# A change to a kernel

A Trainium2 kernel in raw Bass. Each change is traced through the code before it is run; then its result is given, and at the end why.

## The inputs

From the reference program:

~~~python
kernel_name = 'mk_macaron_d2_jaxref_r4_6ea76e'
~~~

The reference program's inputs, by name, type and shape:

~~~text
L0_attn_x: float32 [8, 1024, 256]
L0_attn_w_qkv: float32 [256, 768]
L0_attn_w_out: float32 [256, 256]
L0_attn_b_out: float32 [256]
L0_ffn_Wr: float32 [256, 8]
L0_ffn_br: float32 [8]
L0_ffn_W_up: float32 [4, 256, 682]
L0_ffn_b_up: float32 [4, 682]
L0_ffn_W_down: float32 [8, 682, 256]
L0_ffn_b_down: float32 [8, 256]
L1_attn_ln_gamma: float32 [256]
L1_attn_ln_beta: float32 [256]
L1_attn_in_proj_w: float32 [1024, 256]
L1_attn_conv_w: float32 [512, 1, 4]
L1_attn_conv_b: float32 [512]
L1_attn_x_proj_w: float32 [96, 512]
L1_attn_dt_proj_w: float32 [512, 64]
L1_attn_dt_proj_b: float32 [512]
L1_attn_A_log: float32 [512, 16]
L1_attn_D: float32 [512]
L1_attn_out_proj_w: float32 [256, 512]
L1_ffn_W_r: float32 [256, 256]
L1_ffn_W_k: float32 [256, 256]
L1_ffn_W_v: float32 [256, 256]
L1_ffn_mu_r: float32 [256]
L1_ffn_mu_k: float32 [256]
~~~

## The kernel

This version passes the check below. Parts that the changes do not touch are left out, as marked.

~~~python
import concourse.bass as bass
from concourse import mybir
from contextlib import ExitStack
fp32 = mybir.dt.float32
bf16 = mybir.dt.bfloat16
i32 = mybir.dt.int32
ACT = mybir.ActivationFunctionType
ALU = mybir.AluOpType
AX = mybir.AxisListType
P = 128
B, L, D = 8, 1024, 256
N_TOK = B * L
LT = L // P
DH = D // P
TILES = N_TOK // P
BANK = 512
EPS = 1e-5
E, GS, F = 8, 2, 682
CAP = N_TOK // E
NG = E // GS
FT = 6
FR = F - (FT - 1) * P
ROW = D + E
def hold(eng, sem, value, passed):
    eng.wait_ge(sem, value)
    eng.sem_inc(passed, 1)
class Link:
    def __init__(self, eng, sem):
        self.eng, self.sem, self.base, self.n = eng, sem, 0, 0
# ... lines 30 to 40 left out
class Pool_:
# ... lines 42 to 48 left out
    def sb(self, name, shape, dt=fp32):
        return self.ctx.enter_context(self.nc.sbuf_tensor(f"{self.stage}_{name}", shape, dt))
    def ps(self, name, shape, dt=fp32):
        return self.ctx.enter_context(self.nc.psum_tensor(f"{self.stage}_{name}", shape, dt))
    def sem(self, name):
        self.all_sems.append(self.nc.alloc_semaphore(f"{self.stage}_{name}"))
        return self.all_sems[-1]
    def sems(self, name, n=2):
        return [self.sem(f"{name}{u}") for u in range(n)]
# ... lines 58 to 64 left out
        ins = dve.bn_aggr(mv[:, t, :], stats[:, t, :])
# ... lines 66 to 71 left out
        ins = dve.tensor_scalar(xn[:, t, :], x[:, t, :], mv[:, t, 0:1], rstd[:, t:t + 1],
                                ALU.subtract, ALU.mult)
# ... lines 74 to 82 left out
def moe(nc, tag, x_in, x_out, xn_dram, st_dram, Wr, br, Wup, bup, Wdown, bdown, consts, front=None):
# ... lines 84 to 90 left out
def moe_router(nc, tag, x_in, x_out, xn_dram, Wr, br, consts, logit, front):
    with ExitStack() as ctx:
        a = Pool_(nc, ctx, tag)
        NX, NO, NN, NPS = 5, 4, 3, 8
        ident = a.sb("ident", [P, P])
# ... lines 96 to 106 left out
        ident_loaded, wr_loaded, fills_ready = a.sem("ident_loaded"), a.sem("wr_loaded"), a.sem("fills_ready")
# ... lines 108 to 111 left out
        if front:
# ... lines 113 to 117 left out
            xb_ready, o_ready, y_ready = a.sem("xb_ready"), a.sem("o_ready"), a.sem("y_ready")
        USES = [(b, "o", k) for b in range(2) for k in range(4)] if front else []
        for b_ in range(B):
# ... lines 121 to 124 left out
        def bank(b, kind, k):
            return ps[order_of[(b, kind, k)] % NPS]
        with nc.Block() as block:
# ... lines 128 to 260 left out
            def _(dve):
                def summed(b):
                    dve.wait_ge(xb_ready, b + 1)
                    for k in range(4):
                        dve.wait_ge(o_ready, 4 * b + k + 1)
                        y = xt[b % NX][:, 2 * k:2 * k + 2, :].rearrange("p t d -> p (t d)")
                        dve.tensor_tensor(y, y, bank(b, "o", k)[:, :], ALU.add).then_inc(y_ready, 1)
# ... lines 268 to 314 left out
def moe_choose(nc, tag, xn_dram, st_dram, consts, logit, slots):
    with ExitStack() as ctx:
        a = Pool_(nc, ctx, tag)
        ident = a.sb("ident", [P, P])
# ... lines 319 to 345 left out
        lo = a.sb("lo", [P, 512], bf16)
# ... lines 347 to 355 left out
        consts_loaded = a.sem("consts_loaded")
# ... lines 357 to 360 left out
        pos_ready, posT_ready = a.sem("pos_ready"), a.sem("posT_ready")
# ... lines 362 to 364 left out
        with nc.Block() as block:
# ... lines 366 to 419 left out
            def _(dve):
# ... lines 421 to 485 left out
                for u in range(2):
                    r, v = slice(NH_ * u, NH_ * (u + 1)), slice(8 * u, 8 * (u + 1))
                    link.inc(dve.scalar_tensor_tensor(slots[r, :, :], psO[r, :, v, 1], float(P), idf[r, :, :],
# ... lines 489 to 494 stand in the diff
    with ExitStack() as ctx:
        a = Pool_(nc, ctx, tag)
        ident = a.sb("ident", [P, P])
# ... lines 498 to 503 stand in the diff
        gate = a.sb("gate", [P, NT, HT])
        y = [a.sb(f"y{u}", [P, HT, D]) for u in range(2)]
        psT = [a.ps(f"psT{k}", [P, BANK]) for k in range(2)]
        psU = [a.ps(f"psU{k}", [P, BANK]) for k in range(4)]
        psD = [a.ps(f"psD{k}", [P, BANK]) for k in range(2)]
        ident_loaded, bu_loaded, ones_ready = a.sem("ident_loaded"), a.sem("bu_loaded"), a.sem("ones_ready")
        wup_loaded, wdn_loaded = a.sems("wup_loaded", NG), a.sems("wdn_loaded", E)
        g_loaded = a.sems("g_loaded", AHEAD)
        psT_ready, gT_ready = a.sem("psT_ready"), a.sem("gT_ready")
# ... lines 513 to 530 stand in the diff
                for u in range(2):
                    pool.memset(mid[u][:, FT - 1, :], 1.0).then_inc(ones_ready, 1)
# ... lines 533 to 542 left out
                def add(n):
# ... lines 544 to 548 left out
                    for j in range(HT):
                        k = HT * u + j
                        pool.indirect_dma_start(
                            out=x_out, out_offset=bass.IndirectOffsetOnAxis(ap=slots[:, e, k:k + 1], axis=0),
                            in_=y[u][:, j, :], in_offset=None, compute_op=ALU.add).then_inc(y_added[u], 16)
                for n in range(AHEAD):
                    gather(n)
                for n in range(NT):
                    add(n)
                    if n + AHEAD < NT:
                        gather(n + AHEAD)
                for v in range(2):
                    pool.wait_ge(y_added[v], 16 * HT * E)
# ... lines 562 to 577 stand in the diff
                    u = n % 2
                    for h in range(DH):
                        dve.wait_ge(psT_ready, DH * n + h + 1)
                        dve.tensor_copy(gT[u][:, h, :], psT[h][:, :]).then_inc(gT_ready, 1)
                    dve.tensor_scalar(gate[:, n, :], g[n % AHEAD][:, :, D + n // 2], 0.5, None, ALU.mult).then_inc(gate_ready, 1)
# ... lines 583 to 601 left out
            def _(pe):
                def turn(n):
                    u = n % AHEAD
                    pe.wait_ge(g_loaded[u], 16 * HT * (n // AHEAD + 1))
                    for h in range(DH):
                        if n:
                            pe.wait_ge(gT_ready, DH * (n - 1) + h + 1)
                        for j in range(HT):
                            ins = pe.transpose(psT[h][:, j * P:(j + 1) * P], g[u][:, j, h * P:(h + 1) * P], ident[:, :])
                        ins.then_inc(psT_ready, 1)
                def up(n):
# ... lines 613 to 639 stand in the diff
                for n in range(NT):
# ... lines 641 to 654 left out
def qkv(nc, tag, x_in, qs, ks, vs, Wqkv, consts):
    with ExitStack() as ctx:
        a = Pool_(nc, ctx, tag)
        ident = a.sb("ident", [P, P])
# ... lines 659 to 675 left out
        consts_loaded, fills_ready = a.sem("consts_loaded"), a.sem("fills_ready")
# ... lines 677 to 683 left out
        with nc.Block() as block:
# ... lines 685 to 712 left out
            def _(act):
                def turned(b, k):
# ... lines 715 to 850 left out
def attention(nc, tag, qs, ks, vs, oT, rdd, consts):
    with ExitStack() as ctx:
# ... lines 853 to 870 left out
        on = [a.sb(f"on{u}", [P, L]) for u in range(2)]
# ... lines 872 to 875 left out
        consts_loaded, ones_ready = a.sem("consts_loaded"), a.sem("ones_ready")
# ... lines 877 to 903 left out
        AHEAD = 1.3
# ... lines 905 to 1143 left out
def channel_mix(nc, tag, x_in, x_out, WrT, WkT, WvT, mu, consts):
    with ExitStack() as ctx:
        a = Pool_(nc, ctx, tag)
        ident = a.sb("ident", [P, P])
# ... lines 1148 to 1151 left out
        NX, NPS = 5, 8
# ... lines 1153 to 1159 left out
        before = a.sb("before", [P, 2, DH, L])
# ... lines 1161 to 1165 left out
        xo = [a.sb(f"xo{u}", [P, LT // 2, BANK]) for u in range(2)]
# ... lines 1167 to 1176 left out
        USES = [(b, "t", k) for b in range(2) for k in range(4)]
        for b_ in range(B):
# ... lines 1179 to 1181 left out
        def bank(b, kind, k):
            return ps[order_of[(b, kind, k)] % NPS]
        with nc.Block() as block:
# ... lines 1185 to 1221 left out
            def _(act):
# ... lines 1223 to 1227 left out
                def turned(b):
# ... lines 1229 to 1375 left out
DI, NS, TAPS, DTR = 512, 16, 4, 64
IT_ = DI // P
XR = DTR + 2 * NS
EPS2 = 1e-6
DG = 32
NB = P // DG
NQ = NS // NB
UPB = IT_ * NQ * NB
def mamba_inputs(nc, tag, x_in, x_res, dd, dud, bcd, ucd, zsd, w, consts):
    with ExitStack() as ctx:
        a = Pool_(nc, ctx, tag)
        ident = a.sb("ident", [P, P])
# ... lines 1388 to 1397 left out
        NX, NCV, NPS, NDU = 3, 3, 4, 3
# ... lines 1399 to 1410 left out
        uc = [a.sb(f"uc{u}", [P, IT_, L]) for u in range(2)]
        xd = a.sb("xd", [XR, L])
        dl = [[a.sb(f"dl{u}_{j}", [P, L]) for j in range(IT_)] for u in range(2)]
        pos = [a.sb(f"pos{j}", [P, L]) for j in range(IT_)]
        du = [a.sb(f"du{u}", [P, L]) for u in range(NDU)]
        ps = [a.ps(f"ps{k}", [P, L]) for k in range(NPS)]
        consts_loaded, fills_ready = a.sem("consts_loaded"), a.sem("fills_ready")
        x_loaded, xr_stored = a.sems("x_loaded", NX), a.sem("xr_stored")
# ... lines 1419 to 1423 left out
        c0_ready, c_step, cv_ready, uc_ready = (a.sem(n) for n in ("c0_ready", "c_step", "cv_ready", "uc_ready"))
        zs_ready, xd_ready = a.sem("zs_ready"), a.sem("xd_ready")
        ab_ready, ex_ready, ln_ready, pos_ready = (a.sem(n) for n in ("ab_ready", "ex_ready", "ln_ready", "pos_ready"))
        dl_ready, du_ready = a.sem("dl_ready"), a.sem("du_ready")
        zs_stored, uc_stored, xd_stored = a.sems("zs_stored", IT_), a.sems("uc_stored"), a.sem("xd_stored")
        dl_stored, du_stored = a.sems("dl_stored"), a.sems("du_stored", NDU)
        USES = [(0, "t", 0), (0, "t", 1), (0, "u", 0)]
        for b_ in range(B):
            USES += [(b_, k, j) for k, j in (("u", 1), ("z", 0), ("u", 2), ("z", 1), ("u", 3), ("z", 2), ("z", 3))]
            if b_ + 1 < B:
                USES += [(b_ + 1, "t", 0), (b_ + 1, "t", 1)]
            USES += [(b_, "xp", 0)]
            if b_ + 1 < B:
                USES += [(b_ + 1, "u", 0)]
            USES += [(b_, "dt", j) for j in range(IT_)]
# ... lines 1439 to 1444 stand in the diff
                def load(b):
                    sp.dma_start(xt[b % NX][:, :, :], rows(x_in, b)).then_inc(x_loaded[b % NX], 16)
                def residual(b):
                    sp.wait_ge(xr_ready, b + 1)
                    sp.dma_start(rows(x_res, b), xr[:, :, :]).then_inc(xr_stored, 16)
                def deltas(b, j):
                    n = IT_ * b + j
                    sp.wait_ge(du_ready, n + 1)
                    sp.dma_start(dd[b][j * P:(j + 1) * P, :], dl[b % 2][j][:, :]).then_inc(dl_stored[b % 2], 16)
                    sp.dma_start(dud[b][j * P:(j + 1) * P, :], du[n % NDU][:, :]).then_inc(du_stored[n % NDU], 16)
                load(0)
                for dst, src in ((ident[:, :], consts["ident"]), (vec[:, :], w["vec"]),
                                 (w_in[:, :, :], w["w_in"].rearrange("(h p) e -> p h e", p=P))):
                    sp.dma_start(dst, src).then_inc(consts_loaded, 16)
                load(1)
                for dst, src in ((w_x[:, :, :], w["w_x"].rearrange("(h p) e -> p h e", p=P)), (w_dt[:, :], w["w_dt"])):
                    sp.dma_start(dst, src).then_inc(consts_loaded, 16)
# ... lines 1462 to 1494 left out
            def _(pool):
                pool.memset(neg_half[:, :], -0.5).then_inc(fills_ready, 1)
                pool.wait_ge(fills_ready, 1)
                def scales(b):
# ... lines 1499 to 1509 left out
                    pool.tensor_tensor(vr[:, :], v, r1[:, :], ALU.mult).then_inc(p_step, 1)
                    pool.tensor_scalar(one_r[b % 2][:, :], r1[:, :], 1.0, None, ALU.add).then_inc(scales_ready, 1)
                    pool.wait_ge(p_step, n + 3)
                    pool.tensor_tensor(vrr[:, :], vr[:, :], r1[:, :], ALU.mult).then_inc(p_step, 1)
                    pool.tensor_tensor(mr[b % 2][:, :], m, r1[:, :], ALU.mult).then_inc(scales_ready, 1)
                    pool.wait_ge(p_step, n + 4)
                    pool.tensor_scalar(veps2[:, :], vrr[:, :], EPS2, None, ALU.add).then_inc(p_step, 1)
                    pool.wait_ge(p_step, n + 5)
# ... lines 1518 to 1542 stand in the diff
                    if b >= 2 and h == 0:
                        act.wait_ge(z_ready, IT_ * (b - 1))
                    act.wait_ge(t_ready, DH * b + h + 1)
                    act.activation(hT[b % 2][:, h, :], ps[place(b, "t", h)][:, :], ACT.Identity,
                                   scale=gamma(h), bias=beta(h)).then_inc(hT_ready, 1)
                def tap_last(b, j):
# ... lines 1549 to 1552 left out
                    act.activation(cv[n % NCV][:, :], ps[place(b, "u", j)][:, :], ACT.Identity,
# ... lines 1554 to 1621 left out
            def _(dve):
# ... lines 1623 to 1682 left out
                for b in range(B):
# ... lines 1684 to 1694 left out
                    if b + 3 < B:
# ... lines 1696 to 1701 stand in the diff
                    b, kind, j = use
                    if kind == "u":
                        pe.wait_ge(cv_ready, IT_ * b + j + 1)
                    elif kind == "z":
                        pe.wait_ge(zs_ready, IT_ * b + j + 1)
                    elif kind == "t":
                        pe.wait_ge(hT_ready, DH * b + j + 1)
                    elif kind == "xp":
                        pe.wait_ge(xd_ready, b + 1)
                    else:
                        pe.wait_ge(pos_ready, IT_ * b + j + 1)
# ... lines 1713 to 1752 left out
def mamba_scan(nc, tag, dd, dud, bcd, yd, w_alog, consts):
# ... lines 1754 to 1758 left out
    with ExitStack() as ctx:
        a = Pool_(nc, ctx, tag)
        gsum = a.sb("gsum", [P, DG])
        ident = a.sb("ident", [P, P])
# ... lines 1763 to 1766 left out
        dlt = [a.sb(f"dlt{v}", [P, NB, L]) for v in range(2)]
        duT = [a.sb(f"duT{v}", [P, NC, P]) for v in range(2)]
        du = a.sb("du", [P, L])
        dA = [a.sb(f"dA{k}", [P, L]) for k in range(2)]
        hs = [a.sb(f"hs{k}", [P, L]) for k in range(2)]
        hc = [a.sb(f"hc{k}", [P, L]) for k in range(2 * NB)]
# ... lines 1773 to 1779 stand in the diff
        diag_ready, diag_begun = a.sem("diag_ready"), a.sem("diag_begun")
        dA_ready, dB_ready, scanned, weighed = a.sem("dA_ready"), a.sem("dB_ready"), a.sem("scanned"), a.sem("weighed")
        summed, ys_ready, ys_stored, passed = a.sem("summed"), a.sem("ys_ready"), a.sem("ys_stored"), a.sem("passed")
        SCANNED0, WEIGHED0, SUMMED0, YS0 = 4, 10, 2, 1
        BEFORE = 1
        def place(n, u):
            return n + NS if u and n < TWICE else n
        def due(n, c):
            if n < TWICE:
                return T_B + 2 + (n * NC + c) * 40 // (TWICE * NC)
            if n < 2 * NB:
# ... lines 1791 to 1794 left out
        TURN_AT = {T_B: 0, **{SU * j + T_U: j + 1 for j in range(IT_)}}
        TURNS = len(TURN_AT)
        def turn_count(t, last):
            return 2 + t - (1 if last else 0)
        def order(last):
            out = []
            for k in range(UPB):
                out.append(("unit", k))
                if k in TURN_AT and not (last and TURN_AT[k] in (0, IT_)):
                    out.append(("turn", TURN_AT[k]))
            return out
        def sequences(eng, step):
            with eng.Fori(0, B // 2 - 1) as i:
# ... lines 1808 to 1811 left out
        with nc.Block() as block:
            @block.sync
# ... lines 1814 to 1819 stand in the diff
                    sp.dma_start(dlt[j % 2][DG * k:DG * (k + 1), :, :],
                                 dd[b][j * P:(j + 1) * P, :].rearrange("(r d) t -> d r t", d=DG)).then_inc(dlt_loaded[j % 2], 16)
                def weights(b, g):
                    for k in range(NB):
                        n = NS + NB * g + k
                        sp.dma_start(ct[DG * k:DG * (k + 1), g, :],
                                     bcd[b][n:n + 1, :].to_broadcast([DG, L])).then_inc(ct_loaded[g], 16)
                def inputs(b, j, count):
                    hold(sp, turned, count, passed)
                    sp.dma_start(du[:, :], dud[b][j * P:(j + 1) * P, :]).then_inc(du_loaded, 16)
# ... lines 1830 to 1852 stand in the diff
            @block.scalar
            def _(act):
                act.wait_ge(consts_loaded, 48)
                act.activation(aneg[:, :], aneg[:, :], ACT.Exp).then_inc(a_step, 1)
                act.wait_ge(a_step, 1)
                act.mul(aneg[:, :], aneg[:, :], -1.0).then_inc(a_step, 1)
                act.sem_inc(ys_ready, YS0)
                act.sem_inc(ys_stored, 16)
                act.wait_ge(a_step, 2)
# ... lines 1862 to 1909 left out
                act.sem_inc(diag_ready, sum(n >= NB and c == NC - 1 for n, c in MADE_FIRST))
# ... lines 1911 to 1914 left out
            def _(pe):
                pe.wait_ge(consts_loaded, 48)
                pe.sem_inc(summed, SUMMED0)
                def turn_b(s, loads):
                    hold(pe, du_loaded, 16 * loads, passed)
# ... lines 1920 to 1929 stand in the diff
                    for c in range(NC):
                        for m in range(NB):
                            ins = pe.matmul(psB[s][DG * m:DG * (m + 1), c * P:(c + 1) * P],
                                            duT[j % 2][:, c, DG * r:DG * (r + 1)],
                                            diag[:, place(NB * g + m, u), c, :], start=True, stop=True)
                    ins.then_inc(dB_ready, 1)
                def sums(b, G):
                    g = G % NQ
                    pe.wait_ge(weighed, WEIGHED0 + UPB * b + NB * (G + 1))
# ... lines 1939 to 1944 left out
                    ins.then_inc(summed, 1)
                def step(b, u, last):
                    uses = order(last)
                    before = order(False)
                    for i, (kind, x) in enumerate(uses):
# ... lines 1950 to 1953 left out
                            pe.wait_ge(scanned, SCANNED0 + UPB * b - UPB * back + y + 1)
# ... lines 1955 to 1961 stand in the diff
                            pe.wait_ge(turn_copied, TURNS * b + (turn_count(j, last) + 1 if j else 2))
                        if j == 0 and q % NB == 0:
                            pe.wait_ge(diag_ready, NS * b + NB * (q // NB + 1))
                        unit(x, s, u, j)
                        G = (x - LAG_ - NB + 1) // NB
# ... lines 1967 to 1973 stand in the diff
                        pe.matmul(psY[DG * r:DG * (r + 1), c:c + BANK], gsum[:, :], hc[r][:, c:c + BANK], start=True, stop=False)
                sequences(pe, step)
                sums(B - 1, UPB // NB - 1)
            @block.vector
            def _(dve):
                dve.sem_inc(scanned, SCANNED0)
                dve.wait_ge(turn_copied, 1)
                dve.wait_ge(consts_loaded, 48)
                for n, c in MADE_FIRST:
                    if n >= NB:
# ... lines 1984 to 2009 left out
def mamba_mix(nc, tag, x_res, yd, ucd, zsd, w_outT, d_vec, x_out, WrT, WkT, WvT, mu, consts):
    with ExitStack() as ctx:
        a = Pool_(nc, ctx, tag)
        ident = a.sb("ident", [P, P])
# ... lines 2014 to 2019 left out
        NX, NPS = 4, 8
        g = [a.sb(f"g{u}", [P, IT_, L]) for u in range(2)]
        uc = [a.sb(f"uc{j}", [P, L]) for j in range(IT_)]
# ... lines 2023 to 2030 left out
        before = a.sb("before", [P, 2, DH, L])
# ... lines 2032 to 2035 left out
        y = a.sb("y", [P, LT // 2, BANK])
        xo = [a.sb(f"xo{u}", [P, LT // 2, BANK]) for u in range(2)]
        ps = [a.ps(f"ps{k}", [P, BANK]) for k in range(NPS)]
        w_loaded, mu_loaded, ident_loaded, mix_w_loaded = (a.sem(n) for n in ("w_loaded", "mu_loaded", "ident_loaded", "mix_w_loaded"))
        dv_loaded, omu_ready, fills_ready = a.sem("dv_loaded"), a.sem("omu_ready"), a.sem("fills_ready")
        g_loaded, zs_loaded = a.sems("g_loaded", IT_), a.sems("zs_loaded", IT_)
        x_loaded, xo_stored = a.sems("x_loaded", NX), a.sems("xo_stored")
        skip_ready, gated, o_ready, sum_ready = (a.sem(n) for n in ("skip_ready", "gated", "o_ready", "sum_ready"))
        bn_ready, stats_ready, veps_ready, rstd_ready = (a.sem(n) for n in ("bn_ready", "stats_ready", "veps_ready", "rstd_ready"))
        xn_ready, t_ready, xT_ready = a.sem("xn_ready"), a.sem("t_ready"), a.sem("xT_ready")
        before_ready, mix_ready = a.sem("before_ready"), a.sem("mix_ready")
# ... lines 2047 to 2059 stand in the diff
        with nc.Block() as block:
            @block.sync
            def _(sp):
                def load(b):
# ... lines 2064 to 2076 stand in the diff
                for b in range(3):
                    load(b)
                for b in range(B):
# ... lines 2080 to 2082 left out
                    sp.dma_start(rows(x_out, b), xo[b % 2][:, :, :].rearrange("p c (j d) -> p (c j) d", d=D)).then_inc(xo_stored[b % 2], 16)
                for u in range(2):
                    sp.wait_ge(xo_stored[u], 16 * (B // 2))
            @block.gpsimd
            def _(pool):
                pool.memset(neg_half[:, :], -0.5).then_inc(fills_ready, 1)
                pool.memset(xT[:, :, 0:1], 0.0).then_inc(fills_ready, 1)
                pool.wait_ge(fills_ready, 2)
                def gates(b):
                    for j in range(IT_):
                        pool.wait_ge(zs_loaded[j], 16 * (b + 1))
                        pool.wait_ge(skip_ready, IT_ * b + j + 1)
                        pool.tensor_tensor(g[b % 2][:, j, :], g[b % 2][:, j, :], zs[j][:, :], ALU.mult).then_inc(gated, 1)
                def rstds(b):
                    pool.wait_ge(stats_ready, b + 1)
                    pool.tensor_scalar(veps[:, :], mv[:, :, 1], EPS, None, ALU.add).then_inc(veps_ready, 1)
# ... lines 2099 to 2105 left out
                for b in range(B):
# ... lines 2107 to 2112 left out
                    for c in range(4):
                        pool.wait_ge(y_ready, 4 * b + c + 1)
                        pool.tensor_tensor(xo[b % 2][:, c, :], y[:, c, :],
                                           xt[b % NX][:, 2 * c:2 * c + 2, :].rearrange("p t d -> p (t d)"),
                                           ALU.add).then_inc(xo_ready, 1)
            @block.scalar
            def _(act):
                act.dma_start(dv[:, :], d_vec).then_inc(dv_loaded, 16)
                act.dma_start(w[:, :, :], w_outT.rearrange("(h p) e -> p h e", p=P)).then_inc(w_loaded, 16)
                act.dma_start(ident[:, :], consts["ident"]).then_inc(ident_loaded, 16)
                act.dma_start(mus[:, :, :].rearrange("p a h -> p (a h)"), mu).then_inc(mu_loaded, 16)
                for d_, s_ in ((wk, WkT), (wr, WrT), (wv, WvT)):
                    act.dma_start(d_[:, :, :], s_.rearrange("(h p) d -> p h d", p=P)).then_inc(mix_w_loaded, 16)
                act.wait_ge(fills_ready, 2)
                act.wait_ge(omu_ready, 1)
                def turned(b):
                    if b:
                        act.wait_ge(mix_ready, 4 * b)
                    for k in range(2 * DH):
                        h, q = k // 2, k % 2
                        act.wait_ge(t_ready, 4 * b + k + 1)
                        act.copy(xT[:, h, 1 + q * BANK:1 + (q + 1) * BANK], bank(b, "t", k)[:, :]).then_inc(xT_ready, 1)
# ... lines 2135 to 2147 left out
                for b in range(B):
# ... lines 2149 to 2156 left out
                    for c in range(4):
# ... lines 2158 to 2160 left out
                        act.activation(sg[:, c, :], bank(b, "r", c)[:, :], ACT.Sigmoid).then_inc(sg_ready, 1)
                    if b + 1 < B:
                        turned(b + 1)
                        shifted(b + 1)
            @block.vector
            def _(dve):
                dve.wait_ge(mu_loaded, 16)
                dve.tensor_scalar(omu[:, :, :], mus[:, :, :], -1.0, 1.0, ALU.mult, ALU.add).then_inc(omu_ready, 1)
                dve.wait_ge(dv_loaded, 16)
                def skips(b):
                    for j in range(IT_):
                        dve.wait_ge(g_loaded[j], 32 * (b + 1))
                        dve.scalar_tensor_tensor(g[b % 2][:, j, :], uc[j][:, :], dv[:, j:j + 1], g[b % 2][:, j, :],
                                                 ALU.mult, ALU.add).then_inc(skip_ready, 1)
                def summed(b, k):
                    if k == 0:
                        dve.wait_ge(x_loaded[b % NX], 16 * (b // NX + 1))
                        if b:
                            dve.wait_ge(stats_ready, b)
                    dve.wait_ge(o_ready, 4 * b + k + 1)
                    x = xt[b % NX][:, 2 * k:2 * k + 2, :].rearrange("p t d -> p (t d)")
                    dve.tensor_tensor(x, x, bank(b, "o", k)[:, :], ALU.add).then_inc(sum_ready, 1)
                    dve.wait_ge(sum_ready, 4 * b + k + 1)
                    for t in (2 * k, 2 * k + 1):
                        dve.bn_stats(stats[:, t, :], xt[b % NX][:, t, :]).then_inc(bn_ready, 1)
# ... lines 2186 to 2193 left out
                def normed(b):
# ... lines 2195 to 2198 left out
                    for t in range(LT):
                        dve.tensor_scalar(xn[:, t, :], xt[b % NX][:, t, :], mv[:, t, 0:1],
                                          rstd[:, t:t + 1], ALU.subtract, ALU.mult).then_inc(xn_ready, 1)
                def mixed(b, k):
# ... lines 2203 to 2206 left out
                    dve.scalar_tensor_tensor(mix[:, m, h, :], xT[:, h, 1:1 + L], mus[:, m, h:h + 1],
                                             before[:, m, h, :], ALU.mult, ALU.add).then_inc(mix_ready, 1)
                skips(0)
                for k in range(4):
# ... lines 2211 to 2227 stand in the diff
                        dve.wait_ge(sg_ready, 4 * b + c + 1)
                        dve.wait_ge(v_ready, 4 * b + c + 1)
                        dve.scalar_tensor_tensor(y[:, c, :], bank(b, "v", c)[:, :], 0.5, sg[:, c, :],
                                                 ALU.mult, ALU.mult).then_inc(y_ready, 1)
                        if b + 1 < B:
                            mixed(b + 1, c)
                        if b + 2 < B:
                            summed(b + 2, c)
# ... lines 2236 to 2238 left out
            def _(pe):
# ... lines 2240 to 2262 left out
                def by_row(dst, src, wt, c, ready):
                    for j in range(2):
                        t = 2 * c + j
                        for h in range(DH):
                            ins = pe.matmul(dst[:, j * D:(j + 1) * D], src[:, h, t * P:(t + 1) * P],
# ... lines 2268 to 2274 stand in the diff
                    if kind == "o":
                        outputs(dst, b, k)
                    elif kind == "t":
# ... lines 2278 to 2280 left out
                    elif kind == "k":
# ... lines 2282 to 2306 left out
def laid_out(inputs):
# ... lines 2308 to 2313 left out
    bu = np.zeros((NG, FT * P), np.float32)
# ... lines 2315 to 2333 left out
def build(nc, x, out, w, c):
# ... lines 2335 to 2344 left out
    dd, dud, ucd, zsd = (dram(n, [B, DI, L]) for n in ("dd", "dud", "ucd", "zsd"))
    yd = dram("yd", [1 + B, DI, L])
# ... lines 2347 to 2364 left out
        return nc.dram_tensor(name, a.shape, mybir.dt.from_np(a.dtype), kind="ExternalInput").ap()
# ... lines 2366 to 2371 left out
~~~

## The check

Each version is built for the chip and then run in the instruction-level simulator with its race detector on. The run must end, and the outputs must be finite and agree with the reference within bounds. A version can fail by a data race, a semaphore race, a deadlock, NaN or inf, wrong values, a read of memory that it has not written, or a refusal by the build. The simulator fills memory that was never written with NaN and refuses most reads of bytes that still belong to an earlier tile.

## Change 1, to the kernel above

~~~diff
--- before.py
+++ after.py
@@ -489,6 +489,7 @@
                                                       ALU.mult, ALU.add))
                 link.wait()
 def moe_ffn(nc, tag, x_out, xn_dram, Wup, bup, Wdown, bdown, consts, slots):
+    HI = 64
     HALF, HT = 512, 4
     NT = 2 * E
     AHEAD = 4
@@ -498,6 +499,8 @@
         wup = a.sb("wup", [P, NG, DH, F])
         bu = a.sb("bu", [P, NG, FT])
         wdn = a.sb("wdn", [P, E, FT, D])
+        wdn_hi = a.sb("wdn_hi", [P, E, D])
+        bu_hi = a.sb("bu_hi", [P, NG * FT])
         g = [a.sb(f"g{u}", [P, HT, ROW]) for u in range(AHEAD)]
         gT = [a.sb(f"gT{u}", [P, DH, HALF]) for u in range(2)]
         mid = [a.sb(f"mid{u}", [P, FT, HALF]) for u in range(2)]
@@ -513,18 +516,30 @@
         up_ready, mid_ready = a.sem("up_ready"), a.sem("mid_ready")
         down_ready, y_ready, gate_ready = a.sem("down_ready"), a.sem("y_ready"), a.sem("gate_ready")
         y_added = a.sems("y_added")
+        def up_count(n, f):
+            e, u = n // 2, n % 2
+            return 2 * FT * e + (2 * (FT - 1) + u if f == FT - 1 else (FT - 1) * u + f) + 1
+        def place(n, f):
+            e, u = n // 2, n % 2
+            return ((2 * FT - 1) * e + (2 * (FT - 1) if f == FT - 1 else (FT - 1) * u + f)) % 4
+        def freed(n, f):
+            e, m = n // 2, (2 * (FT - 1) if f == FT - 1 else (FT - 1) * (n % 2) + f) - 4
+            return 2 * FT * e + m + 1 if m >= 0 else 2 * FT * (e - 1) + m + 2 * FT - 1 + (2 if m == -1 else 1)
         with nc.Block() as block:
             @block.sync
             def _(sp):
                 sp.dma_start(ident[:, :], consts["ident"]).then_inc(ident_loaded, 16)
                 sp.dma_start(bu[:, :, :].rearrange("p g f -> p (g f)"), bup).then_inc(bu_loaded, 16)
+                sp.dma_start(bu_hi[HI:HI + FR, :], bup[0:FR, :]).then_inc(bu_loaded, 16)
                 for e in range(E):
                     if e % GS == 0:
                         sp.dma_start(wup[:, e // GS, :, :],
                                      Wup.rearrange("g (h p) f -> g p h f", p=P)[e // GS]).then_inc(wup_loaded[e // GS], 16)
                     for dst, src in ((wdn[:, e, 0:FT - 1, :], Wdown[:, 0:(FT - 1) * P, :].rearrange("e (j p) d -> e p j d", p=P)),
                                      (wdn[0:FR, e, FT - 1, :], Wdown[:, (FT - 1) * P:F, :]),
-                                     (wdn[FR:FR + 1, e, FT - 1, :], bdown.rearrange("e (o d) -> e o d", o=1))):
+                                     (wdn[FR:FR + 1, e, FT - 1, :], bdown.rearrange("e (o d) -> e o d", o=1)),
+                                     (wdn_hi[HI:HI + FR, e, :], Wdown[:, (FT - 1) * P:F, :]),
+                                     (wdn_hi[HI + FR:HI + FR + 1, e, :], bdown.rearrange("e (o d) -> e o d", o=1))):
                         sp.dma_start(dst, src[e]).then_inc(wdn_loaded[e], 16)
             @block.gpsimd
             def _(pool):
@@ -562,16 +577,21 @@
             @block.scalar
             def _(act):
                 act.wait_ge(ones_ready, 2)
-                act.wait_ge(bu_loaded, 16)
+                act.wait_ge(bu_loaded, 32)
+                def inner(n, f):
+                    u, grp = n % 2, n // (2 * GS)
+                    act.wait_ge(up_ready, up_count(n, f))
+                    lo, r = (HI, FR) if f == FT - 1 and u else (0, FR if f == FT - 1 else P)
+                    bias = bu_hi[lo:lo + r, grp * FT + f:grp * FT + f + 1] if lo else bu[0:r, grp, f:f + 1]
+                    act.activation(mid[u][lo:lo + r, f, :], psU[place(n, f)][lo:lo + r, :], ACT.Silu, bias=bias).then_inc(mid_ready, 1)
                 for n in range(NT):
-                    u, grp = n % 2, n // (2 * GS)
                     if n >= 2:
                         act.wait_ge(down_ready, 2 * (n - 1))
-                    for f in range(FT):
-                        r = P if f < FT - 1 else FR
-                        act.wait_ge(up_ready, FT * n + f + 1)
-                        act.activation(mid[u][0:r, f, :], psU[(FT * n + f) % 4][0:r, :], ACT.Silu,
-                                       bias=bu[0:r, grp, f:f + 1]).then_inc(mid_ready, 1)
+                    for f in range(FT - 1):
+                        inner(n, f)
+                    if n % 2:
+                        inner(n - 1, FT - 1)
+                        inner(n, FT - 1)
             @block.vector
             def _(dve):
                 def take(n):
@@ -613,27 +633,35 @@
                     u, grp = n % 2, n // (2 * GS)
                     pe.wait_ge(gT_ready, DH * n + DH)
                     pe.wait_ge(wup_loaded[grp], 16)
-                    for f in range(FT):
-                        r, m = P if f < FT - 1 else FR, FT * n + f
-                        if m >= 4:
-                            pe.wait_ge(mid_ready, m - 3)
+                    for f in range(FT - 1):
+                        if freed(n, f) > 0:
+                            pe.wait_ge(mid_ready, freed(n, f))
                         for h in range(DH):
-                            ins = pe.matmul(psU[m % 4][0:r, :], wup[:, grp, h, f * P:f * P + r], gT[u][:, h, :],
+                            ins = pe.matmul(psU[place(n, f)][:, :], wup[:, grp, h, f * P:(f + 1) * P], gT[u][:, h, :],
                                             start=(h == 0), stop=(h == DH - 1))
                         ins.then_inc(up_ready, 1)
+                    if u:
+                        pe.wait_ge(mid_ready, freed(n, FT - 1))
+                        for h in range(DH):
+                            for v in range(2):
+                                ins = pe.matmul(psU[place(n, FT - 1)][HI * v:HI * v + FR, :], wup[:, grp, h, (FT - 1) * P:F],
+                                                gT[v][:, h, :], start=(h == 0), stop=(h == DH - 1))
+                                if h == DH - 1:
+                                    ins.then_inc(up_ready, 1)
                 def down(n):
                     e, u = n // 2, n % 2
-                    pe.wait_ge(mid_ready, FT * (n + 1))
-                    pe.wait_ge(wdn_loaded[e], 48)
+                    pe.wait_ge(mid_ready, 2 * FT * e + 2 * FT - 1 + u)
+                    pe.wait_ge(wdn_loaded[e], 16 * 5)
                     for k in range(2):
                         if n:
                             pe.wait_ge(y_ready, 2 * (n - 1) + k + 1)
                         for j in range(2):
                             t = 2 * k + j
                             for f in range(FT):
-                                r = P if f < FT - 1 else FR + 1
-                                ins = pe.matmul(psD[k][:, j * D:(j + 1) * D], mid[u][0:r, f, t * P:(t + 1) * P],
-                                                wdn[0:r, e, f, :], start=(f == 0), stop=(f == FT - 1))
+                                lo, r = (HI * u, FR + 1) if f == FT - 1 else (0, P)
+                                wd = wdn_hi[lo:lo + r, e, :] if lo else wdn[0:r, e, f, :]
+                                ins = pe.matmul(psD[k][:, j * D:(j + 1) * D], mid[u][lo:lo + r, f, t * P:(t + 1) * P],
+                                                wd, start=(f == 0), stop=(f == FT - 1))
                         ins.then_inc(down_ready, 1)
                 pe.wait_ge(ident_loaded, 16)
                 turn(0)
@@ -1439,6 +1467,15 @@
         order_of = {use: i for i, use in enumerate(USES)}
         def place(b, kind, j):
             return order_of[(b, kind, j)] % NPS
+        def deltas(eng, b, j):
+            n = IT_ * b + j
+            eng.wait_ge(ln_ready, n + 1)
+            eng.wait_ge(pos_ready, n + 1)
+            eng.tensor_tensor(dl[b % 2][j][:, :], pos[j][:, :], dl[b % 2][j][:, :], ALU.add).then_inc(dl_ready, 1)
+            eng.wait_ge(dl_ready, n + 1)
+            if n >= NDU:
+                eng.wait_ge(du_stored[n % NDU], 16 * (n // NDU))
+            eng.tensor_tensor(du[n % NDU][:, :], dl[b % 2][j][:, :], uc[b % 2][:, j, :], ALU.mult).then_inc(du_ready, 1)
         with nc.Block() as block:
             @block.sync
             def _(sp):
@@ -1518,25 +1555,14 @@
                     pool.tensor_tensor(r2[:, :], veps2[:, :], neg_half[:, :], ALU.pow).then_inc(r2_ready, 1)
                     pool.wait_ge(r2_ready, b + 1)
                     pool.tensor_tensor(r12[b % 2][:, :], r1[:, :], r2[:, :], ALU.mult).then_inc(scales_ready, 1)
-                def deltas(b, j):
-                    n = IT_ * b + j
-                    pool.wait_ge(ln_ready, n + 1)
-                    pool.wait_ge(pos_ready, n + 1)
-                    pool.tensor_tensor(dl[b % 2][j][:, :], pos[j][:, :], dl[b % 2][j][:, :], ALU.add).then_inc(dl_ready, 1)
-                    pool.wait_ge(dl_ready, n + 1)
-                    if n >= NDU:
-                        pool.wait_ge(du_stored[n % NDU], 16 * (n // NDU))
-                    pool.tensor_tensor(du[n % NDU][:, :], dl[b % 2][j][:, :], uc[b % 2][:, j, :], ALU.mult).then_inc(du_ready, 1)
                 scales(0)
                 scales(1)
                 for b in range(B):
                     if b:
                         for j in range(IT_):
-                            deltas(b - 1, j)
+                            deltas(pool, b - 1, j)
                     if b + 2 < B:
                         scales(b + 2)
-                for j in range(IT_):
-                    deltas(B - 1, j)
             @block.scalar
             def _(act):
                 def turned(b, h):
@@ -1696,6 +1722,8 @@
                         gathered(b + 3)
                     if b + 2 < B:
                         residual(b + 2)
+                for j in range(IT_):
+                    deltas(dve, B - 1, j)
             @block.tensor
             def _(pe):
                 def released(use):
@@ -1773,7 +1801,7 @@
         ys = a.sb("ys", [P, L])
         psB = [a.ps(f"psB{k}", [P, L]) for k in range(3)]
         psY = a.ps("psY", [P, L])
-        consts_loaded, a_step = a.sem("consts_loaded"), a.sem("a_step")
+        consts_loaded, a_step, first_loaded = a.sem("consts_loaded"), a.sem("a_step"), a.sem("first_loaded")
         ct_loaded = a.sems("ct_loaded", NQ)
         dlt_loaded, du_loaded = a.sems("dlt_loaded"), a.sem("du_loaded")
         turned, turn_copied = a.sem("turned"), a.sem("turn_copied")
@@ -1814,6 +1842,7 @@
             def _(sp):
                 sp.dma_start(ident[:, :], consts["ident"]).then_inc(consts_loaded, 16)
                 sp.dma_start(du[0:NS, :], bcd[0][0:NS, :]).then_inc(du_loaded, 16)
+                sp.dma_start(dA[1][:, :], dud[0][0:P, :]).then_inc(first_loaded, 16)
                 sp.dma_start(gsum[:, :], consts["gsum"]).then_inc(consts_loaded, 16)
                 sp.dma_start(aneg[:, :], w_alog).then_inc(consts_loaded, 16)
                 def deltas(b, j, k):
@@ -1830,23 +1859,25 @@
                 def step(b, u, last):
                     for j in range(IT_):
                         s = SU * j
-                        if j == 0 and not last:
+                        more = j < IT_ - 1 or not last
+                        rows_first = j == 0 and not last
+                        if rows_first:
                             hold(sp, turned, TURNS * b + 2, passed)
                             sp.dma_start(du[0:NS, :], bcd[b + 1][0:NS, :]).then_inc(du_loaded, 16)
-                        if j < IT_ - 1 or not last:
+                        elif more:
+                            inputs(b + (j + 1) // IT_, (j + 1) % IT_, TURNS * b + turn_count(j + 1, last))
+                        if more:
                             for k in range(NB):
+                                if rows_first and k == NB - 1:
+                                    inputs(b, 1, TURNS * b + turn_count(1, last))
                                 hold(sp, scanned, SCANNED0 + UPB * b + s + 3 * k, passed)
                                 deltas(b + (j + 1) // IT_, (j + 1) % IT_, k)
-                        if j < IT_ - 1 or not last:
-                            inputs(b + (j + 1) // IT_, (j + 1) % IT_, TURNS * b + turn_count(j + 1, last))
                     if not last:
                         for g in range(NQ):
                             hold(sp, weighed, WEIGHED0 + UPB * b + SU * (IT_ - 1) + NB * (g + 1), passed)
                             weights(b + 1, g)
                 for k in range(NB):
                     deltas(0, 0, k)
-                sp.wait_ge(turned, 1)
-                sp.dma_start(du[:, :], dud[0][0:P, :]).then_inc(du_loaded, 16)
                 for g in range(NQ):
                     weights(0, g)
                 sequences(sp, step)
@@ -1920,10 +1951,9 @@
                     for c in range(NC):
                         ins = pe.transpose(psB[s][:, c * NS:(c + 1) * NS], du[0:NS, c * P:(c + 1) * P], ident[0:NS, 0:NS])
                     ins.then_inc(turned, 1)
-                def turn_u(s, loads):
-                    hold(pe, du_loaded, 16 * loads, passed)
+                def turn_u(s, src):
                     for c in range(NC):
-                        ins = pe.transpose(psB[s][:, c * P:(c + 1) * P], du[:, c * P:(c + 1) * P], ident[:, :])
+                        ins = pe.transpose(psB[s][:, c * P:(c + 1) * P], src[:, c * P:(c + 1) * P], ident[:, :])
                     ins.then_inc(turned, 1)
                 def unit(k, s, u, j):
                     g, r = k % SU // NB, k % NB
@@ -1955,7 +1985,12 @@
                         else:
                             pe.wait_ge(turn_copied, TURNS * b - TURNS * back + turn_count(y, last and not back) + 1)
                         if kind == "turn":
-                            (turn_u if x else turn_b)(s, TURNS * b + turn_count(x, last) + 1)
+                            loads = TURNS * b + turn_count(x, last)
+                            if x:
+                                hold(pe, du_loaded, 16 * loads, passed)
+                                turn_u(s, du)
+                            else:
+                                turn_b(s, loads)
                             continue
                         j, q = x // SU, x % SU
                         if q == 0:
@@ -1967,7 +2002,8 @@
                         if (x - LAG_ - NB + 1) % NB == 0:
                             sums(b if G >= 0 else b - 1, G % (UPB // NB))
                 turn_b(0, 1)
-                turn_u(1, 2)
+                pe.wait_ge(first_loaded, 16)
+                turn_u(1, dA[1])
                 pe.wait_ge(weighed, WEIGHED0)
                 for c in range(0, L, BANK):
                     for r in range(NB):
@@ -2047,13 +2083,14 @@
         k_ready, kr_ready, ka_ready = a.sem("k_ready"), a.sem("kr_ready"), a.sem("ka_ready")
         r_ready, sg_ready, v_ready, y_ready = a.sem("r_ready"), a.sem("sg_ready"), a.sem("v_ready"), a.sem("y_ready")
         xo_ready = a.sem("xo_ready")
-        USES = [(b, kind, k) for b, kind in ((0, "o"), (0, "t"), (1, "o")) for k in range(4)]
+        USES = [(0, kind, k) for kind in "ot" for k in range(4)]
         for b_ in range(B):
             USES += [(b_, kind, k) for kind in "kr" for k in range(4)]
-            USES += [(b_ + 1, "t", k) for k in range(4) if b_ + 1 < B]
+            USES += [(1, "o", k) for k in range(4) if b_ == 0]
             for k in range(4):
                 USES += [(b_, "v", k)]
                 USES += [(b_ + 2, "o", k)] if b_ + 2 < B else []
+                USES += [(b_ + 1, "t", h) for h in range(4) if k == 0 and b_ + 1 < B]
         order_of = {use: i for i, use in enumerate(USES)}
         def bank(b, kind, k):
             return ps[order_of[(b, kind, k)] % NPS]
@@ -2064,13 +2101,17 @@
                     u = b % NX
                     if b >= NX:
                         sp.wait_ge(xo_ready, 4 * (b - NX + 1))
+                    if b >= 2:
+                        sp.wait_ge(o_ready, 4 * (b - 1))
+                    if b:
+                        for j in range(IT_):
+                            sp.dma_start(g[b % 2][:, j, :], yd[b][j * P:(j + 1) * P, :]).then_inc(g_loaded[j], 16)
                     for j in range(IT_):
-                        if b >= 2 and j == 0:
-                            sp.wait_ge(o_ready, 4 * (b - 1))
                         if b:
                             sp.wait_ge(skip_ready, IT_ * (b - 1) + j + 1)
                             sp.wait_ge(gated, IT_ * (b - 1) + j + 1)
-                        sp.dma_start(g[b % 2][:, j, :], yd[b][j * P:(j + 1) * P, :]).then_inc(g_loaded[j], 16)
+                        else:
+                            sp.dma_start(g[0][:, j, :], yd[0][j * P:(j + 1) * P, :]).then_inc(g_loaded[j], 16)
                         sp.dma_start(uc[j][:, :], ucd[b][j * P:(j + 1) * P, :]).then_inc(g_loaded[j], 16)
                         sp.dma_start(zs[j][:, :], zsd[b][j * P:(j + 1) * P, :]).then_inc(zs_loaded[j], 16)
                     sp.dma_start(xt[u][:, :, :], rows(x_res, b)).then_inc(x_loaded[u], 16)
@@ -2211,17 +2252,19 @@
                     summed(0, k)
                 gathered(0)
                 normed(0)
-                skips(1)
                 for k in range(4):
                     mixed(0, k)
+                skips(1)
                 for k in range(4):
                     summed(1, k)
                 gathered(1)
                 for b in range(B):
-                    if b + 2 < B:
+                    if b + 2 < B and b:
                         skips(b + 2)
                     if b + 1 < B:
                         normed(b + 1)
+                    if b == 0:
+                        skips(2)
                     for c in range(4):
                         if b:
                             dve.wait_ge(xo_ready, 4 * (b - 1) + c + 1)
@@ -2268,7 +2311,18 @@
                                             wt[:, h, :], start=(h == 0), stop=(h == DH - 1))
                     ins.then_inc(ready, 1)
                 pe.wait_ge(w_loaded, 16)
+                for j in range(IT_):
+                    pe.wait_ge(gated, j + 1)
+                    for k in range(4):
+                        for c in range(2):
+                            t = 2 * k + c
+                            ins = pe.matmul(bank(0, "o", k)[:, c * D:(c + 1) * D], g[0][:, j, t * P:(t + 1) * P], w[:, j, :],
+                                            start=(j == 0), stop=(j == IT_ - 1))
+                        if j == IT_ - 1:
+                            ins.then_inc(o_ready, 1)
                 for i, (b, kind, k) in enumerate(USES):
+                    if (b, kind) == (0, "o"):
+                        continue
                     dst = ps[i % NPS]
                     if i >= NPS:
                         released(*USES[i - NPS])
~~~

### Trace

1. Hunks in order.
- moe_ffn: new `HI`, `wdn_hi`, `bu_hi`; new counts `up_count`, `place`, `freed`; extra loads on `bu_loaded` and `wdn_loaded`; the last slice (f=5) of two halves shares one `psU` bank, at partitions 0 and 64.
- mamba_inputs: `deltas` takes an engine; the last batch moves from the pool queue to the vector queue (`dl_ready`, `du_ready`).
- mamba_scan: first `dud` rows go to `dA[1]` on `first_loaded`; `du` loads are reordered; `turn_u` takes its source.
- mamba_mix: `USES` reordered; `load(b)` issues all four `g` loads first for b>0; `skips` reordered; batch 0's output matmuls run j-outermost over four banks.

2. moe_ffn counts. FR = 682-640 = 42. One pair e makes 12 increments: n even f=0..4 gives 1..5, n odd 6..10, then tails 11 and 12. `up_count(1,5)` = 10+1+1 = 12 and `up_count(0,5)` = 11, which is PE's order in the tail (v inside h=1). Banks per pair are 11. At e=1, idx 0 gives m=-4, `freed` = 0-4+11+1 = 8, which is idx 7's activation; m=-1 gives 12, both halves of the shared bank. At e=0 negative m gives at most 0 and no wait. These counts agree.

3. Is the shared bank legal? `psU[...][HI * v:HI * v + FR, :]` names partitions 0..41 and 64..105. By the Trainium skill's PSUM page a start clears only the bank's written quadrants: 0-1 and 2-3. The interleaved h groups are therefore independent. For the down product, `mid[u][64:107]` meets `wdn_hi[64:107]`; row 106 holds 1.0 from the memset against `bdown`. `bu_hi[64:106]` is loaded and `bu_loaded` waits 32; `wdn_loaded` waits 80 for five loads. All bytes have writers.

4. Does `down(n)` for even n wait for a tail issued later on PE? It waits `12 * e + 11`, which needs `up(n+1)`. PE's loop body is left out, so the order of `down` against the next `up` cannot be settled. The same body decides whether `gT[0]` survives until the odd half's tail reads it.

5. mamba_inputs. Vector waits `ln_ready` 29 and `pos_ready` 29 for n=28, then increments `dl_ready`. It multiplies after `du_stored[1]` reaches 144, which covers n=25. Pool's multiply for n=27 increments the same `du_ready`, and SP waits for 28. Nothing printed orders pool's increment 28 before vector's increment 29. Vector's loop body and the producers of `pos` are largely left out, so this remains a possible fault, not a settled one.

6. mamba_scan. `dA[1]` is filled by `dma_start(dA[1][:, :], dud[0][0:P, :])`, and PE waits `first_loaded` 16 before transposing it. The second count of `du_loaded` disappears with that load, and the loop uses `16 * loads` with `loads = TURNS * b + turn_count(x, last)`. At b=0, not last, x=1 gives 3. The loads are the initial rows (1), next batch's rows (2), then `inputs(b, 1, ...)` (3), so that closes. For x=0 the count is 2, which is next batch's rows. Each later `du` load follows a hold on `turned`. Whether `dA[1]`'s first scalar write follows the transpose rests on left-out lines, though `turn_copied` covers at least the first turn.

7. mamba_mix `load`. For b=0 the SP issues, per j, `g[0]` and `uc[j]`, both with `.then_inc(g_loaded[j], 16)`. For b=1: `b >= NX` is false with NX=4, `b >= 2` is false, then at once `if b: for j ...: sp.dma_start(g[b % 2][:, j, :], ...).then_inc(g_loaded[j], 16)`. No wait on SP stands between `load(0)` and these four loads, since `for b in range(3): load(b)` calls them back to back.

8. Can the third increment meet batch 0's wait? The reader is `dve.wait_ge(g_loaded[j], 32 * (b + 1))`, so `skips(0)` wants 32. Three loads may be in flight on `g_loaded[j]`: `g[0]`, `uc[j]` of batch 0, and `g[1]`. Any two make 32. With `g[0]` landed and some engines already through `uc[j]` and `g[1]`, the wait passes while other engines' part of `uc[j]` is still travelling, and `scalar_tensor_tensor` reads that part of `uc[j]` unwritten.

9. Does issue order on SP save it? The DMA page of the Trainium skill says completion is not FIFO per issuing engine, and that two DMAs in flight sharing one semaphore can let the earlier's wait pass early. So it does not. The removed form placed `skip_ready` and `gated` waits ahead of each `g` load, so the next batch's increments could not arrive until batch b-1's wait had passed.

10. Middle and last trips. For b=2 the new wait is `o_ready, 4`, which shows batch 0's products done. Batch 1's `skips` wait of 64 need not have passed when `g` of batch 2 is issued: increments 1..4 plus batch 2's `g` make five candidates for the 64. The same holds at b=7, where `o_ready` 24 covers batch 5 and not `skips(6)`. The fault recurs in every batch.

11. mamba_mix prologue on PE. For each bank k, `c in range(2)` writes columns 0..255 and 256..511 with `start=(j == 0)`. At j=0 the start for c=1 clears the written bits of the whole 2 KiB bank, c=0's columns included. At j=1, c=0 finds its bits clear and overwrites, so the j=0 product of t=0,2,4,6 is lost. The PSUM page states exactly this. On the chip the result is finite and wrong for batch 0, on every schedule.

12. Order of the remaining changes. `USES` begins with (0,"o") in banks 0..3, matching `bank(0, "o", k)`; the later loop skips those four entries. `mixed(0)` before `skips(1)` moves only vector work, and `normed(1)` before `skips(2)` likewise. `released` is left out, so its counts are not settled.

13. Weighing. Two faults are certain from the printed lines. The shared `g_loaded[j]` makes batch 0's wait satisfiable by different increments, and the detector meets it when the mix stage starts, at `skips(0)`. The lost partial sums of step 11 come after that. Steps 4 and 5 stay possible; step 5, if real, is also a semaphore race. The forecast is a semaphore race on `g_loaded`, with wrong values behind it.

Verdict before the run: it fails with a semaphore race (chance of passing: 3 in 100).

### Result

The version failed with a semaphore race.

~~~text
SemaphoreRace: DVE (I-28002) increments semaphore 130:s1_du_ready from 28 to 29 and is not ordered after SP (I-26436)'s wait for it >= 28, which can be met by Pool (I-26780) (incremented it to 28) and also by this update: on hardware the wait may pass after either.
~~~

## Trying a fix

Step 5 found it as possible. SP's wait for `du_ready` 28 counts Pool's multiply of n=27; the vector queue's n=28 makes 29 unordered behind either. Making vector wait for 28 closes it. The same slip on `g_loaded` (steps 7 to 10) and step 11's lost sums are mended too.

~~~diff
--- before.py
+++ after.py
@@ -1723,4 +1723,5 @@
                     if b + 2 < B:
                         residual(b + 2)
+                dve.wait_ge(du_ready, IT_ * (B - 1))
                 for j in range(IT_):
                     deltas(dve, B - 1, j)
@@ -2075,5 +2076,6 @@
         w_loaded, mu_loaded, ident_loaded, mix_w_loaded = (a.sem(n) for n in ("w_loaded", "mu_loaded", "ident_loaded", "mix_w_loaded"))
         dv_loaded, omu_ready, fills_ready = a.sem("dv_loaded"), a.sem("omu_ready"), a.sem("fills_ready")
-        g_loaded, zs_loaded = a.sems("g_loaded", IT_), a.sems("zs_loaded", IT_)
+        g_loaded, zs_loaded = a.sems("g_loaded", 2 * IT_), a.sems("zs_loaded", IT_)
+        uc_loaded = a.sems("uc_loaded", IT_)
         x_loaded, xo_stored = a.sems("x_loaded", NX), a.sems("xo_stored")
         skip_ready, gated, o_ready, sum_ready = (a.sem(n) for n in ("skip_ready", "gated", "o_ready", "sum_ready"))
@@ -2106,5 +2108,5 @@
                     if b:
                         for j in range(IT_):
-                            sp.dma_start(g[b % 2][:, j, :], yd[b][j * P:(j + 1) * P, :]).then_inc(g_loaded[j], 16)
+                            sp.dma_start(g[b % 2][:, j, :], yd[b][j * P:(j + 1) * P, :]).then_inc(g_loaded[IT_ * (b % 2) + j], 16)
                     for j in range(IT_):
                         if b:
@@ -2113,5 +2115,5 @@
                         else:
                             sp.dma_start(g[0][:, j, :], yd[0][j * P:(j + 1) * P, :]).then_inc(g_loaded[j], 16)
-                        sp.dma_start(uc[j][:, :], ucd[b][j * P:(j + 1) * P, :]).then_inc(g_loaded[j], 16)
+                        sp.dma_start(uc[j][:, :], ucd[b][j * P:(j + 1) * P, :]).then_inc(uc_loaded[j], 16)
                         sp.dma_start(zs[j][:, :], zsd[b][j * P:(j + 1) * P, :]).then_inc(zs_loaded[j], 16)
                     sp.dma_start(xt[u][:, :, :], rows(x_res, b)).then_inc(x_loaded[u], 16)
@@ -2211,5 +2213,6 @@
                 def skips(b):
                     for j in range(IT_):
-                        dve.wait_ge(g_loaded[j], 32 * (b + 1))
+                        dve.wait_ge(g_loaded[IT_ * (b % 2) + j], 16 * (b // 2 + 1))
+                        dve.wait_ge(uc_loaded[j], 16 * (b + 1))
                         dve.scalar_tensor_tensor(g[b % 2][:, j, :], uc[j][:, :], dv[:, j:j + 1], g[b % 2][:, j, :],
                                                  ALU.mult, ALU.add).then_inc(skip_ready, 1)
@@ -2318,5 +2321,5 @@
                             t = 2 * k + c
                             ins = pe.matmul(bank(0, "o", k)[:, c * D:(c + 1) * D], g[0][:, j, t * P:(t + 1) * P], w[:, j, :],
-                                            start=(j == 0), stop=(j == IT_ - 1))
+                                            start=(j == 0 and c == 0), stop=(j == IT_ - 1))
                         if j == IT_ - 1:
                             ins.then_inc(o_ready, 1)
~~~

Vector's increments now follow Pool's 28. Each `g` load of one parity follows `o_ready` for that buffer's last batch, and each `uc` load follows the skip that read the previous one, so no count is shared in flight. One start per bank keeps both column halves. Eight more semaphores are taken. A left-out user of `g_loaded`, the first write of `dA[1]`, and the feed-forward order on PE remain risks. Chance of passing: 77 in 100.

The patched version stopped with an error in the simulator.

~~~text
RuntimeError: I-44526: start=False matmul into s3_ps0 outside an open accumulation group in that PSUM bank (none started, already stopped, or the data belongs to another group): missing start=True?
~~~

### A second try, on top of the first

The `du_ready` race is gone, and the run now reaches the mix stage's first output products, where the first patch fell short. `s3_ps0` is bank 0 of `USES`. With `stop=(j == IT_ - 1)` on both halves, c=0's matmul at j=3 stops the bank's group, and the simulator refuses c=1's `start=False` matmul that follows it. Restoring `start=(j == 0)` alone would bring back step 11: c=1's start clears the bits of columns 0..255 while c=0's sum over j is still open, so two groups stand open in one bank. A repair has to start each half and still close c=0 before c=1 starts. Moving the c loop outside j does both: c=0 runs j=0..3 over four banks and stops, then c=1 does. `o_ready` belongs only to c=1's last j, so its four counts stay.

~~~diff
--- before.py
+++ after.py
@@ -2315,13 +2315,13 @@
                     ins.then_inc(ready, 1)
                 pe.wait_ge(w_loaded, 16)
-                for j in range(IT_):
-                    pe.wait_ge(gated, j + 1)
-                    for k in range(4):
-                        for c in range(2):
+                for c in range(2):
+                    for j in range(IT_):
+                        pe.wait_ge(gated, j + 1)
+                        for k in range(4):
                             t = 2 * k + c
                             ins = pe.matmul(bank(0, "o", k)[:, c * D:(c + 1) * D], g[0][:, j, t * P:(t + 1) * P], w[:, j, :],
-                                            start=(j == 0 and c == 0), stop=(j == IT_ - 1))
-                        if j == IT_ - 1:
-                            ins.then_inc(o_ready, 1)
+                                            start=(j == 0), stop=(j == IT_ - 1))
+                            if c == 1 and j == IT_ - 1:
+                                ins.then_inc(o_ready, 1)
                 for i, (b, kind, k) in enumerate(USES):
                     if (b, kind) == (0, "o"):
~~~

Each bank now has one open group at a time: c=1's start clears bits of finished columns and leaves their data, the order `by_row` already uses. `o_ready` still rises 1 to 4 in bank order, after both halves. The repeated `gated` waits were met in the first pass, and Pool's later increments follow those counted. What remains is left-out code after this point: `released` under the new `USES`. Chance of passing: 82 in 100.

The patched version passed the check.

The pass confirms the three mends together; none was tested alone, and nothing was run on a chip. This cures the fault. Vector's wait before its first add also keeps `dl_ready` in order, but gives up starting batch 7's sums while Pool is still on batch 6. In the prologue, c=1 waits for all of c=0. "A repair has to start each half" is too strong: by the written bits, c=0's start already serves both halves of its bank, and what the simulator refused was c=1's last `start=False` matmul, after c=0's `stop` had closed the group.

## Why change 1 failed

Deciding rule, which the message applies: a wait is racy if an increment that it did not count can also meet it and is ordered neither after the wait nor after the increments that it counted. Before the change, Pool's single queue made every increment, so each followed the ones counted.

A second fault lay in the prologue. The bits alone would let c=1 overwrite without its own start; the second run's message shows that the simulator wants `start=False` matmuls inside an open accumulation group, and c=0's `stop` had closed that group before c=1's last matmul.

A chip could be harmed by the first fault (not run): the architecture page of the Trainium skill says that engines run in parallel, ordered only by semaphores. Vector's increment could come while Pool's last multiply is unfinished, and SP would store an old `du[0]` to `dud`.

The trace in hindsight. The forecast was right in its kind, a semaphore race. Its leading cause was another one. Step 5 had the true pair but left it "a possible fault, not a settled one", resting on left-out lines; the result settles it.

Step 13 is false in "The forecast is a semaphore race on `g_loaded`": the reported race is on `du_ready`. Step 10 is false in "The fault recurs in every batch": `skips(7)` waits for 256, all 16 loads, so no later load can stand in.

Steps 7 to 9 and 11 hold in the code; no run reported either fault. The patched version mends both, by splitting `g_loaded` and by closing one column half before the next starts. Step 4's order is left out of print, but the patched version passes with those lines unchanged.

To carry over. When the last iterations of a loop move to another engine, check every semaphore that both engines now increment: for each wait that does not count a given increment but could be met by it, that increment must be ordered after the wait or after the increments which the wait counts. Otherwise the moved part needs its own semaphore and counts.
